# A change to a kernel

A Trainium2 kernel in Tile. Each change is traced through the code before it is run; then its result is given, and at the end why.

## The inputs

From the reference program:

~~~python
kernel_name = 'mk_decoder_postln_d2_seqx_r4_c6d460'
~~~

The reference program's inputs, by name, type and shape:

~~~text
x: float32 [4, 512, 512]
ctx_1024: float32 [4, 512, 256]
L0_attn_q_w: float32 [512, 512]
L0_attn_q_b: float32 [512]
L0_attn_k_w: float32 [512, 512]
L0_attn_k_b: float32 [512]
L0_attn_v_w: float32 [512, 512]
L0_attn_v_b: float32 [512]
L0_attn_o_w: float32 [512, 512]
L0_attn_o_b: float32 [512]
L0_xattn_in_proj_w: float32 [512, 256]
L0_xattn_conv_w: float32 [512, 1, 4]
L0_xattn_conv_b: float32 [512]
L0_xattn_x_proj_w: float32 [48, 512]
L0_xattn_dt_proj_w: float32 [512, 16]
L0_xattn_dt_proj_b: float32 [512]
L0_xattn_A_log: float32 [512, 16]
L0_xattn_D: float32 [512]
L0_ffn_w_fc: float32 [1280, 512]
L0_ffn_w_proj: float32 [512, 1280]
L1_attn_weight_qkv: float32 [768, 512]
L1_attn_weight_proj: float32 [512, 512]
L1_xattn_Wq: float32 [512, 2048]
L1_xattn_Wk: float32 [256, 2048]
L1_xattn_Wv: float32 [256, 2048]
L1_xattn_Wo: float32 [2048, 512]
L1_xattn_gq: float32 [128]
L1_xattn_gk: float32 [128]
L1_ffn_lut: float32 [16]
L1_ffn_gate_idx: int32 [1376, 512]
L1_ffn_up_idx: int32 [1376, 512]
L1_ffn_down_idx: int32 [512, 1376]
~~~

## The kernel

This version passes the check below.

~~~python
from collections import deque
from contextlib import ExitStack
import numpy as np
import concourse.bass as bass
import concourse.tile as tile
from concourse import mybir
from concourse.masks import make_identity
from concourse._compat import with_exitstack
F32 = mybir.dt.float32
F32R = mybir.dt.float32r
I32 = mybir.dt.int32
AF = mybir.ActivationFunctionType
ALU = mybir.AluOpType
AX = mybir.AxisListType
NB = 4
T = 512
D = 512
SP_QUADS = (
    (-2.321687378756357, 0.43240706918640565),
    (-1.4247363777333693, 2.702104908211726),
    (-0.0822521082478041, 3.2574703000495675),
    (1.0093577039499766, 1.1060629067889431),
)
SP_LEAD = 0.005232681294100975
FILL = dict(pre=(1, 1, 1, 1), mid=(2, 2, 1, 1), qkv=(1, 1, 0, 0), out=((1, 1), (1, 1), (0, 0), (0, 0)), rms=(1, 1, 0, 0))
F1_IN = (None, None, 0, 1)
LUT_AT = 2
MAGIC = 1597463040.0
SQ128 = 11.313708498984761
@with_exitstack
def decoder_kernel(ctx: ExitStack, tc: tile.TileContext, a: dict, out: bass.AP):
    nc = tc.nc
    V, S, G, PE, DM = nc.vector, nc.scalar, nc.gpsimd, nc.tensor, nc.sync
    def pool(name, bufs, **kw):
        return ctx.enter_context(tc.tile_pool(name=name, bufs=bufs, **kw))
    cpool = pool("c", 1)
    psa = pool("psa", 1, space=bass.MemoryType.PSUM)
    psm = pool("psm", 4, space=bass.MemoryType.PSUM)
    dram = pool("dr", 1, space=bass.MemoryType.DRAM)
    sb = pool("sb", 2)
    def mm_ps():
        return psm.tile([128, 512], F32, tag="mm", name="mmps")
    def tile2(tag, bufs, dt=F32, shape=(128, 512)):
        return sb.tile(list(shape), dt, tag=tag, name=tag, bufs=bufs)
    def tmp():
        return tile2("tmp", 5)
    ident = cpool.tile([128, 128], F32, name="ident")
    make_identity(nc, ident[:])
    ones32 = cpool.tile([128, 32], F32, name="ones32")
    V.memset(ones32[:], 1.0 / 128)
    onesN = cpool.tile([128, 128], F32, name="onesN")
    V.memset(onesN[:], 1.0)
    ones2 = cpool.tile([128, 128], F32R, name="ones2")
    V.tensor_copy(ones2[:], onesN[:])
    mask32 = cpool.tile([128, 128], F32, name="mask32")
    V.memset(mask32[:], 0.0)
    mask4 = cpool.tile([128, 4], F32, name="mask4")
    V.memset(mask4[:], 0.0)
    for j in range(4):
        V.memset(mask32[32 * j:32 * j + 32, 32 * j:32 * j + 32], 1.0)
        V.memset(mask4[32 * j:32 * j + 32, j:j + 1], 1.0)
    def cload(name, shape):
        t = cpool.tile(list(shape), F32, name="c_" + name)
        DM.dma_start(t[:], a[name])
        return t
    conv_w = cload("conv_w", (128, 4, 4))
    conv_b = cload("conv_b", (128, 4))
    dtb = cload("dt_b", (128, 4))
    Dp = cload("Dp", (128, 4))
    V.tensor_scalar(Dp[:], Dp[:], 0.5, None, ALU.mult)
    Aneg = cload("A_log", (128, 64))
    S.activation(Aneg[:], Aneg[:], AF.Exp)
    V.tensor_scalar(Aneg[:], Aneg[:], -1.0, None, ALU.mult)
    xpw = cload("x_projT", (128, 4, 128))
    bq = cload("q_b", (128, 4))
    xsc = cpool.tile([128, 1], F32, name="xsc")
    V.memset(xsc[:], 0.5)
    V.tensor_reduce(xsc[0:32, :], ident[0:32, 16:32], AX.X, ALU.add)
    V.tensor_scalar(xsc[0:32, :], xsc[0:32, :], -0.25, 0.5, ALU.mult, ALU.add)
    nbq = cpool.tile([128, 4], F32, name="nbq")
    V.tensor_scalar(nbq[:], bq[:], -1.0, None, ALU.mult)
    spc = cpool.tile([128, 4], F32, name="spc")
    for i, (qa, _) in enumerate(SP_QUADS):
        V.memset(spc[:, i:i + 1], qa)
    browt = cpool.tile([66, 512], F32R, name="browt")
    dtw = cload("dt_projT", (128, 128))
    brow = {}
    dA = []
    NDA = 2
    for i in range(NDA):
        t = cpool.tile([128, 2, 512], F32, name=f"dA{i}")
        G.memset(t[:, :, 0:1], 0.0)
        dA.append(t)
    dA_i = [0]
    gqk = cpool.tile([128, 1], F32, name="gqk")
    nguard = cpool.tile([128, 1], F32, name="nguard")
    lutb = cpool.tile([128, 16], F32, name="lutb")
    lutd = cpool.tile([128, 8], F32, name="lutd")
    def consts_brow():
        for bi, nm in enumerate(("k_b", "v_b", "o_b")):
            p0 = 32 * bi
            r0 = tmp()
            hi, lo = tile2("hh", 3, F32R), tile2("hl", 3, F32R)
            DM.dma_start(r0[0:1, :], a[nm])
            V.tensor_copy(hi[0:1, :], r0[0:1, :])
            V.tensor_tensor(lo[0:1, :], r0[0:1, :], hi[0:1, :], ALU.subtract)
            DM.dma_start(browt[p0:p0 + 1, :].bitcast(F32), hi[0:1, :].bitcast(F32))
            DM.dma_start(browt[p0 + 1:p0 + 2, :].bitcast(F32), lo[0:1, :].bitcast(F32))
            brow[nm] = (ones2[p0:p0 + 2, :], browt[p0:p0 + 2, :])
    def consts_late():
        gq = cload("gq", (128, 1))
        gk = cload("gk", (128, 1))
        V.tensor_tensor(gqk[:], gq[:], gk[:], ALU.mult)
        DM.dma_start(lutb[:], a["lut"].broadcast_to([128, 16]))
        lv = lutb[:].rearrange("p (j two) -> p j two", two=2)
        V.tensor_tensor(lutd[:], lv[:, :, 1], lv[:, :, 0], ALU.subtract)
        grow = tmp()
        DM.dma_start(grow[:, 0:128], a["gq_row"].broadcast_to([128, 128]))
        DM.dma_start(grow[:, 128:256], a["gk_row"].broadcast_to([128, 128]))
        V.tensor_tensor(grow[:, 0:128], grow[:, 0:128], grow[:, 128:256], ALU.mult)
        V.scalar_tensor_tensor(grow[:, 128:256], grow[:, 0:128], -1.0, grow[:, 0:128], ALU.mult, ALU.max)
        V.tensor_reduce(nguard[:], grow[:, 128:256], AX.X, ALU.max)
        V.tensor_scalar(nguard[:], nguard[:], -SQ128, 60.0, ALU.mult, ALU.add)
        V.tensor_scalar(nguard[:], nguard[:], 0.0, None, ALU.min)
    def dscr(name, shape, dt=F32):
        return dram.tile(list(shape), dt, name="d_" + name, tag="d_" + name)
    NCH = dict(q_w=4, k_w=4, v_w=4, o_w=4, in_w=2, wq_a=4, wkv_a=2, wp_a=4,
               Wq=16, Wk=8, Wv=8, Wo=16, gate=10, up=10, down=10)
    wsc = {k: [dscr(f"{k}{c}", (128, 2, 512)) for c in range(n)] for k, n in NCH.items()}
    wsc["gateL"] = [dscr("gateL", (128, 2, 384))]
    wsc["upL"] = [dscr("upL", (128, 2, 384))]
    wsc["downL"] = [dscr("downL", (96, 2, 512))]
    wsc["fc"] = [dscr(f"fc{c}", (128, 512)) for c in range(10)]
    wsc["pj"] = [dscr(f"pj{c}", (128, 512)) for c in range(10)]
    wsc["ctx"] = [dscr(f"ctx{c}", (128, 2, 512)) for c in range(8)]
    x1_d = [[dscr(f"x1_{b}_{k}", (128, 512)) for k in range(4)] for b in range(NB)]
    xs_d = [[dscr(f"xs_{b}_{k}", (128, 512)) for k in range(4)] for b in range(NB)]
    xo_d = [[dscr(f"xo_{b}_{k}", (128, 512)) for k in range(4)] for b in range(NB)]
    bc_d = [dscr(f"bc{b}", (32, 512)) for b in range(NB)]
    K_d = [[dscr(f"K{b}_{h}", (128, 2, 512)) for h in range(16)] for b in range(NB)]
    V_d = [[[dscr(f"V{b}_{g}_{k}", (128, 4, 129)) for k in range(4)] for g in range(4)] for b in range(NB)]
    sk_d = [[dscr(f"sk{b}_{g}", (4, 512)) for g in range(4)] for b in range(NB)]
    sq_d = [[dscr(f"sq{b}_{g}", (4, 512)) for g in range(4)] for b in range(NB)]
    rq_d = [[dscr(f"rq{b}_{g}", (4, 512)) for g in range(4)] for b in range(NB)]
    kv_d = [[dscr(f"kv{b}_{k}", (128, 256)) for k in range(4)] for b in range(NB)]
    def split_raw(src, hi, lo, p=128):
        raw = tile2("xe", 2)
        DM.dma_start(raw[:p], src)
        S.copy(hi, raw[:p])
        G.tensor_tensor(lo, raw[:p], hi, ALU.subtract)
    have = set()
    def wload(name, c, p=128, w=512, keep=True):
        t = sb.tile([128, 2, w], F32R, tag="wst", name="wst", bufs=6)
        if (name, c) in have or name in ("gate", "up", "down", "gateL", "upL", "downL"):
            DM.dma_start(t[:p].bitcast(F32), wsc[name][c])
        else:
            split_raw(a[name][c], t[:p, 0, :], t[:p, 1, :], p)
            if keep:
                G.dma_start(wsc[name][c], t[:p].bitcast(F32))
                have.add((name, c))
        return t
    tern = {}
    def tern_stats(name):
        acc = cpool.tile([128, 10], F32, name="ta_" + name)
        for c in range(10):
            raw = tile2("rb", 2)
            DM.dma_start(raw[:], a[name][c])
            S.activation(raw[:], raw[:], AF.Abs, accum_out=acc[:, c:c + 1])
        s1 = cpool.tile([128, 1], F32, name="ts_" + name)
        V.tensor_reduce(s1[:], acc[:], AX.X, ALU.add)
        ps = mm_ps()
        PE.matmul(ps[:, 0:1], onesN[:], s1[:], start=True, stop=True)
        m = cpool.tile([128, 3], F32, name="tm_" + name)
        V.tensor_scalar(m[:, 0:1], ps[:, 0:1], 1.0 / 655360.0, 1e-5, ALU.mult, ALU.max)
        V.tensor_scalar(m[:, 1:2], m[:, 0:1], 0.7, None, ALU.mult)
        V.tensor_scalar(m[:, 2:3], m[:, 1:2], -1.0, None, ALU.mult)
        tern[name] = m
    def tern_scale():
        s = cpool.tile([128, 1], F32, name="tsc")
        mf, mp = tern["fc"], tern["pj"]
        V.tensor_tensor(s[:], mf[:, 0:1], mf[:, 0:1], ALU.mult)
        V.tensor_tensor(s[:], s[:], mp[:, 0:1], ALU.mult)
        tern["all"] = s
    def tern_prep(name):
        m = tern[name]
        for c in range(10):
            for o in (0, 256):
                q = sb.tile([128, 256], F32, tag="l_leaf", name="l_leaf", bufs=4)
                lt = sb.tile([128, 256], F32, tag="l_bit", name="l_bit", bufs=4)
                raw = q[:]
                DM.dma_start(raw, a[name][c][:, o:o + 256])
                V.tensor_scalar(lt[:], raw, m[:, 2:3], None, ALU.is_lt)
                V.scalar_tensor_tensor(q[:], raw, m[:, 1:2], lt[:], ALU.is_gt, ALU.subtract)
                G.dma_start(wsc[name][c][:, o:o + 256], q[:])
    def tern_load(name, c):
        q = tile2("pt", 4, F32R)
        DM.dma_start(q[:].bitcast(F32), wsc[name][c])
        return q
    def prep_lut(name, c, p=128, w=512):
        hw = w // 2
        for o in (0, hw):
            bits = []
            for k in range(4):
                bits.append(sb.tile([128, 256], I32, tag="l_bit", name="l_bit", bufs=4))
            idx = bits[3]
            DM.dma_start(idx[:p, :hw], a[name][c][:, o:o + hw])
            for k in range(4):
                V.tensor_scalar(bits[k][:p, :hw], idx[:p, :hw], 1 << k, None, ALU.bitwise_and)
            st = []
            for j in range(8):
                t = sb.tile([128, 256], F32, tag="l_leaf", name="l_leaf", bufs=4)
                if j % 2 == 0:
                    S.activation(t[:p, :hw], bits[0][:p, :hw], AF.Identity,
                                 scale=lutd[:p, j:j + 1], bias=lutb[:p, 2 * j:2 * j + 1])
                else:
                    G.tensor_scalar(t[:p, :hw], bits[0][:p, :hw], lutd[:p, j:j + 1],
                                    lutb[:p, 2 * j:2 * j + 1], ALU.mult, ALU.add)
                cur = (t, 0)
                while st and st[-1][1] == cur[1]:
                    lo_t, lev = st.pop()
                    V.copy_predicated(lo_t[:p, :hw], bits[lev + 1][:p, :hw], cur[0][:p, :hw])
                    cur = (lo_t, lev + 1)
                st.append(cur)
            w_t = st[0][0]
            hl = sb.tile([128, 2, 256], F32R, tag="l_hl", name="l_hl", bufs=1)
            S.copy(hl[:p, 0, :hw], w_t[:p, :hw])
            G.tensor_tensor(hl[:p, 1, :hw], w_t[:p, :hw], hl[:p, 0, :hw], ALU.subtract)
            G.dma_start(wsc[name][c][:, :, o:o + hw], hl[:p, :, :hw].bitcast(F32))
    def mm3(ps, lh, ll, rh, rl, start, stop):
        PE.matmul(ps, lh, rh, start=start, stop=False)
        PE.matmul(ps, lh, rl, start=False, stop=False)
        PE.matmul(ps, ll, rh, start=False, stop=stop)
    def rsqrt(src, w, eps, post=None):
        m = sb.tile([128, 16], F32, tag="rs_m", name="rs_m", bufs=3)
        hv = sb.tile([128, 16], F32, tag="rs_h", name="rs_h", bufs=3)
        y = sb.tile([128, 16], F32, tag="rs_y", name="rs_y", bufs=4)
        t = sb.tile([128, 16], F32, tag="rs_t", name="rs_t", bufs=3)
        it = sb.tile([128, 16], I32, tag="rs_i", name="rs_i", bufs=3)
        V.tensor_scalar(m[:, :w], src, eps, None, ALU.add)
        V.tensor_scalar(hv[:, :w], m[:, :w], -0.5, None, ALU.mult)
        V.tensor_scalar(it[:, :w], m[:, :w].bitcast(I32), 1, None, ALU.logical_shift_right)
        V.tensor_scalar(y[:, :w].bitcast(I32), it[:, :w], -1.0, MAGIC, ALU.mult, ALU.add)
        for i in range(3):
            V.tensor_tensor(t[:, :w], y[:, :w], y[:, :w], ALU.mult)
            V.tensor_tensor(t[:, :w], t[:, :w], hv[:, :w], ALU.mult)
            V.scalar_tensor_tensor(y[:, :w], t[:, :w], 1.5, y[:, :w], ALU.add, ALU.mult)
        if post is not None:
            V.tensor_scalar(y[:, :w], y[:, :w], post, None, ALU.mult)
        return y
    def ln_stats(mv, k, x):
        st = sb.tile([128, 6], F32, tag="bst", name="bst", bufs=4)
        V.bn_stats(st[:], x)
        V.bn_aggr(mv[:, k, :], st[:])
    def new_mv():
        return sb.tile([128, 4, 2], F32, tag="mv", name="mv", bufs=3)
    def ln_apply(x, mv, k, r, eng):
        if eng is V:
            V.tensor_scalar(x, x, mv[:, k, 0:1], r[:, k:k + 1], ALU.subtract, ALU.mult)
        else:
            nm = sb.tile([128, 1], F32, tag="nm", name="nm", bufs=4)
            V.scalar_tensor_tensor(nm[:], mv[:, k, 0:1], -1.0, r[:, k:k + 1], ALU.mult, ALU.mult)
            if eng is S:
                S.activation(x, x, AF.Identity, scale=r[:, k:k + 1], bias=nm[:])
            else:
                G.tensor_scalar(x, x, r[:, k:k + 1], nm[:], ALU.mult, ALU.add)
    def layernorm(xr, engs=(None, None, None, None)):
        mv = new_mv()
        for tb in range(4):
            ln_stats(mv, tb, xr[:, tb, :])
        r = rsqrt(mv[:, :, 1], 4, 1e-5)
        for tb in range(4):
            ln_apply(xr[:, tb, :], mv, tb, r, engs[tb] or V)
    def ln1(x):
        mv = new_mv()
        ln_stats(mv, 0, x)
        r = rsqrt(mv[:, 0:1, 1], 1, 1e-5)
        ln_apply(x, mv, 0, r, V)
    def new_xT():
        h = sb.tile([128, 4, 512], F32R, tag="xTh", name="xTh", bufs=1)
        l = sb.tile([128, 4, 512], F32R, tag="xTl", name="xTl", bufs=1)
        return h, l
    def transpose_split(src, h, l):
        ps = mm_ps()
        for fb in range(4):
            PE.transpose(ps[:, fb * 128:(fb + 1) * 128], src[:, fb * 128:(fb + 1) * 128], ident[:])
        pv = ps[:].rearrange("p (f t) -> p f t", f=4)
        S.copy(h, pv)
        V.tensor_tensor(l, pv, h, ALU.subtract)
    def to_xT(src):
        h, l = new_xT()
        for tb in range(4):
            ts = slice(tb * 128, tb * 128 + 128)
            transpose_split(src(tb), h[:, :, ts], l[:, :, ts])
        return h, l
    def accs():
        return [psa.tile([128, 512], F32, tag=f"acc{i}", name=f"acc{i}") for i in range(4)]
    fillers = deque()
    def fill(n=1):
        for _ in range(n):
            if fillers:
                fillers.popleft()()
    ow = []
    def load_ow():
        for kb in range(4):
            if kb < 2:
                t = tile2("kt", 2, F32R, (128, 2, 512))
                hi, lo = t[:, 0, :], t[:, 1, :]
            else:
                hi, lo = tile2("qh", 2, F32R)[:], tile2("ql", 2, F32R)[:]
            split_raw(a["o_w"][kb], hi, lo)
            ow.append((hi, lo))
    def stage_A(b):
        h, l = new_xT()
        for kb in range(4):
            raw = tmp()
            DM.dma_start(raw[:], a["xT"][b, kb])
            S.copy(h[:, kb, :], raw[:])
            G.tensor_tensor(l[:, kb, :], raw[:], h[:, kb, :], ALU.subtract)
        qp = []
        for ob in range(4):
            w = wload("q_w", ob)
            ps = mm_ps()
            for kb in range(4):
                ks = slice(kb * 128, kb * 128 + 128)
                mm3(ps[:], w[:, 0, ks], w[:, 1, ks], h[:, kb, :], l[:, kb, :], kb == 0, kb == 3)
            t, e = tile2("qg", 6), tmp()
            S.activation(e[:], ps[:], AF.Relu, scale=-1.0, bias=nbq[:, ob:ob + 1])
            S.activation(e[:], e[:], AF.Exp, scale=-1.0)
            S.activation(t[:], ps[:], AF.Relu, bias=bq[:, ob:ob + 1])
            G.tensor_tensor(t[:], t[:], e[:], ALU.add)
            qp.append(t)
            yield
        kw = [wload("k_w", kb) for kb in range(4)]
        kp = []
        for tb in range(4):
            ts = slice(tb * 128, tb * 128 + 128)
            ps = mm_ps()
            PE.matmul(ps[:], *brow["k_b"], start=True, stop=False)
            for kb in range(4):
                mm3(ps[:], h[:, kb, ts], l[:, kb, ts], kw[kb][:, 0, :], kw[kb][:, 1, :], False, kb == 3)
            t, e = tile2("pt", 4), tmp()
            S.activation(e[:], ps[:], AF.Relu, scale=-1.0)
            S.activation(e[:], e[:], AF.Exp, scale=-1.0)
            V.scalar_tensor_tensor(t[:], ps[:], 0.0, e[:], ALU.max, ALU.add)
            kp.append(t)
            yield
        vw = [wload("v_w", kb) for kb in range(4)]
        vv = []
        for tb in range(4):
            ts = slice(tb * 128, tb * 128 + 128)
            ps = mm_ps()
            PE.matmul(ps[:], *brow["v_b"], start=True, stop=False)
            for kb in range(4):
                mm3(ps[:], h[:, kb, ts], l[:, kb, ts], vw[kb][:, 0, :], vw[kb][:, 1, :], False, kb == 3)
            t = tile2("sq", 4, shape=(128, 4, 129))
            S.copy(t[:, :, 0:128], ps[:].rearrange("p (g e) -> p g e", g=4))
            G.memset(t[:, :, 128:129], 1.0)
            vv.append(t)
            yield
        kvt = tile2("vh", 2, shape=(128, 4, 132))
        kvm = [kvt[:, g, :] for g in range(4)]
        for g in range(4):
            ps = mm_ps()
            gs = slice(g * 128, g * 128 + 128)
            for tb in range(4):
                PE.matmul(ps[:, 0:129], kp[tb][:, gs], vv[tb][:, g, :], start=tb == 0, stop=tb == 3)
            t = kvm[g]
            V.tensor_tensor(t[:, 0:128], ps[:, 0:128], mask32[:], ALU.mult)
            V.tensor_scalar(t[:, 128:132], mask4[:], ps[:, 128:129], None, ALU.mult)
        yield
        prev = None
        for tb in range(5):
            nxt = None
            if tb < 4:
                ts = slice(tb * 128, tb * 128 + 128)
                at = tmp()
                for hf in range(2):
                    ps = mm_ps()
                    for g2 in range(2):
                        g = 2 * hf + g2
                        PE.matmul(ps[:, g2 * 132:g2 * 132 + 132], qp[g][:, ts], kvm[g], start=True, stop=True)
                    pv = ps[:, 0:264].rearrange("p (g e) -> p g e", g=2)
                    rz = sb.tile([128, 2, 4], F32, tag="A_rz", name="A_rz", bufs=4)
                    V.tensor_scalar(rz[:], pv[:, :, 128:132], 1e-6, None, ALU.add)
                    V.reciprocal(rz[:], rz[:])
                    V.tensor_tensor(
                        at[:, hf * 256:hf * 256 + 256].rearrange("p (g h d) -> p g h d", g=2, h=4),
                        pv[:, :, 0:128].rearrange("p g (h d) -> p g h d", h=4),
                        rz[:].unsqueeze(3).broadcast_to([128, 2, 4, 32]), ALU.mult)
                nxt = (tb, at)
            if prev is not None:
                ptb, pat = prev
                ah, al = tile2("hh", 3, F32R, (128, 4, 128)), tile2("hl", 3, F32R, (128, 4, 128))
                transpose_split(pat[:], ah[:], al[:])
                xt = tile2("on", 2)
                DM.dma_start(xt[:], a["x_tok"][b][:, ptb, :])
                ps = mm_ps()
                PE.matmul(ps[:], *brow["o_b"], start=True, stop=False)
                for kb in range(4):
                    mm3(ps[:], ah[:, kb, :], al[:, kb, :], ow[kb][0], ow[kb][1], False, kb == 3)
                V.tensor_tensor(xt[:], ps[:], xt[:], ALU.add)
                ln1(xt[:])
                DM.dma_start(x1_d[b][ptb], xt[:])
            prev = nxt
            yield
    mst = {}
    def units_MP(b):
        st = {}
        def start():
            st["u"] = sb.tile([128, 4, 512], F32, tag="M_u", name="M_u", bufs=1)
            st["dt"] = sb.tile([128, 4, 512], F32, tag="M_dt", name="M_dt", bufs=1)
            st["v"] = sb.tile([128, 4, 512], F32, tag="M_v", name="M_v", bufs=1)
            mst[b] = st
        def conv(d2):
            if d2 == 0:
                start()
            u = st["u"]
            ct = [wload("ctx", 2 * b + kb) for kb in range(2)]
            w = [wload("in_w", kb) for kb in range(2)]
            for db in (2 * d2, 2 * d2 + 1):
                dsl = slice(db * 128, db * 128 + 128)
                ps = mm_ps()
                for kb in range(2):
                    mm3(ps[:], w[kb][:, 0, dsl], w[kb][:, 1, dsl], ct[kb][:, 0, :], ct[kb][:, 1, :],
                        kb == 0, kb == 1)
                pad = tile2("rms", 1, shape=(128, 516))
                G.memset(pad[:, 0:3], 0.0)
                S.copy(pad[:, 3:515], ps[:])
                c = tmp()
                V.tensor_scalar(c[:], pad[:, 0:512], conv_w[:, db, 0:1], conv_b[:, db:db + 1], ALU.mult, ALU.add)
                for j in range(1, 4):
                    V.scalar_tensor_tensor(c[:], pad[:, j:j + 512], conv_w[:, db, j:j + 1], c[:], ALU.mult, ALU.add)
                th = tmp()
                S.activation(th[:], c[:], AF.Tanh, scale=0.5)
                V.scalar_tensor_tensor(u[:, db, :], th[:], 1.0, c[:], ALU.add, ALU.mult)
        def xproj():
            u = st["u"]
            ps = mm_ps()
            for db in range(4):
                PE.matmul(ps[:], xpw[:, db, :], u[:, db, :], start=db == 0, stop=db == 3)
            xd = tile2("M_xd", 1)
            S.activation(xd[:], ps[:], AF.Identity, scale=xsc[:])
            DM.dma_start(bc_d[b][0:16, :], xd[16:32, :])
            DM.dma_start(bc_d[b][16:32, :], xd[48:64, :])
            st["xd"] = xd
        def dtp(db):
            u, dt, v, xd = st["u"], st["dt"], st["v"], st["xd"]
            dsl = slice(db * 128, db * 128 + 128)
            ps = mm_ps()
            rs = slice(32 * db, 32 * db + 16)
            PE.matmul(ps[:], dtw[rs, :], xd[rs, :], start=True, stop=True)
            e, acc = tmp(), tmp()
            S.activation(e[:], ps[:], AF.Abs, bias=dtb[:, db:db + 1])
            S.activation(e[:], e[:], AF.Exp, scale=-1.0)
            V.tensor_scalar(dt[:, db, :], ps[:], dtb[:, db:db + 1], 0.0, ALU.add, ALU.max)
            for i, (_, qb) in enumerate(SP_QUADS):
                q = tmp()
                S.activation(q[:], e[:], AF.Square, bias=spc[:, i:i + 1])
                V.scalar_tensor_tensor(acc[:], q[:], qb, e[:] if i == 0 else acc[:], ALU.add, ALU.mult)
            V.scalar_tensor_tensor(dt[:, db, :], acc[:], SP_LEAD, dt[:, db, :], ALU.mult, ALU.add)
            G.tensor_tensor(v[:, db, :], u[:, db, :], dt[:, db, :], ALU.mult)
            G.tensor_scalar(u[:, db, :], u[:, db, :], Dp[:, db:db + 1], 0.0, ALU.mult, ALU.add)
        return [lambda: conv(0), lambda: conv(1), xproj] + [lambda db=db: dtp(db) for db in range(4)]
    def stage_M(b):
        y, dt, v = mst[b]["u"], mst[b]["dt"], mst[b]["v"]
        for n2 in range(8):
            Bt = sb.tile([128, 2, 512], F32, tag="M_BC", name="M_BC", bufs=3)
            Ct = sb.tile([128, 2, 512], F32, tag="M_BC", name="M_BC", bufs=3)
            DM.dma_start(Bt[:], bc_d[b][2 * n2:2 * n2 + 2, :].rearrange("(o n) t -> o n t", o=1).broadcast_to([128, 2, 512]))
            DM.dma_start(Ct[:], bc_d[b][16 + 2 * n2:18 + 2 * n2, :].rearrange("(o n) t -> o n t", o=1).broadcast_to([128, 2, 512]))
            for db in range(4):
                da = dA[dA_i[0] % NDA]
                dA_i[0] += 1
                for j in range(2):
                    n = 2 * n2 + j
                    S.activation(da[:, j, 1:512], dt[:, db, 1:512], AF.Exp, scale=Aneg[:, db * 16 + n:db * 16 + n + 1])
                s = sb.tile([128, 2, 512], F32, tag="M_s", name="M_s", bufs=2)
                V.tensor_tensor(s[:], v[:, db:db + 1, :].broadcast_to([128, 2, 512]), Bt[:], ALU.mult)
                sf = s[:].rearrange("p n t -> p (n t)")
                V.tensor_tensor_scan(sf, da[:].rearrange("p n t -> p (n t)"), sf, 0.0, ALU.mult, ALU.add)
                V.tensor_tensor(s[:], s[:], Ct[:], ALU.mult)
                G.tensor_tensor(y[:, db, :], s[:, 0, :], y[:, db, :], ALU.add)
                G.tensor_tensor(y[:, db, :], s[:, 1, :], y[:, db, :], ALU.add)
    def stage_G(b):
        y = mst[b]["u"]
        xr = sb.tile([128, 4, 512], F32, tag="xr", name="xr", bufs=1)
        for k in range(4):
            DM.dma_start(xr[:, k, :], x1_d[b][k])
        for db in range(4):
            sg = tmp()
            S.activation(sg[:], xr[:, db, :], AF.Tanh, scale=0.5)
            V.scalar_tensor_tensor(sg[:], sg[:], 1.0, xr[:, db, :], ALU.add, ALU.mult)
            V.scalar_tensor_tensor(y[:, db, :], sg[:], 0.5, y[:, db, :], ALU.mult, ALU.mult)
        for lb in range(4):
            ps = mm_ps()
            for db in range(4):
                PE.transpose(ps[:, db * 128:db * 128 + 128], y[:, db, lb * 128:lb * 128 + 128], ident[:])
            V.tensor_tensor(xr[:, lb, :], ps[:], xr[:, lb, :], ALU.add)
        layernorm(xr, (V, S, V, G))
        return xr
    def stage_F0(xr, side):
        h, l = to_xT(lambda tb: xr[:, tb, :])
        acc = accs()
        prev = None
        for c in range(11):
            nxt = None
            if c < 10:
                w = tern_load("fc", c)
                ps = mm_ps()
                for kb in range(4):
                    ks = slice(kb * 128, kb * 128 + 128)
                    PE.matmul(ps[:], w[:, ks], h[:, kb, :], start=kb == 0, stop=False)
                    PE.matmul(ps[:], w[:, ks], l[:, kb, :], start=False, stop=kb == 3)
                r = tmp()
                S.activation(r[:], ps[:], AF.Relu)
                hh, hl = tile2("hh", 3, F32R), tile2("hl", 3, F32R)
                S.activation(hh[:], r[:], AF.Square)
                V.scalar_tensor_tensor(r[:], ps[:], 0.0, r[:], ALU.max, ALU.mult)
                V.tensor_tensor(hl[:], r[:], hh[:], ALU.subtract)
                nxt = (hh, hl, tern_load("pj", c))
            if prev is not None:
                hh, hl, wp = prev
                for tb in range(4):
                    ts = slice(tb * 128, tb * 128 + 128)
                    PE.matmul(acc[tb][:], hh[:, ts], wp[:], start=c == 1, stop=False)
                    PE.matmul(acc[tb][:], hl[:, ts], wp[:], start=False, stop=c == 10)
            prev = nxt
            if side and c >= 2:
                side.popleft()()
        while side:
            side.popleft()()
        for tb in range(4):
            V.scalar_tensor_tensor(xr[:, tb, :], acc[tb][:], tern["all"][:], xr[:, tb, :], ALU.mult, ALU.add)
        layernorm(xr, (V, S, V, G))
    def stage_L1A_qkv(b, xr):
        h, l = to_xT(lambda tb: xr[:, tb, :])
        wq = [wload("wq_a", kb) for kb in range(4)]
        wkv = [wload("wkv_a", c) for c in range(2)]
        qs = []
        for tb in range(4):
            ts = slice(tb * 128, tb * 128 + 128)
            psq = mm_ps()
            for kb in range(4):
                mm3(psq[:], h[:, kb, ts], l[:, kb, ts], wq[kb][:, 0, :], wq[kb][:, 1, :], kb == 0, kb == 3)
            psk = mm_ps()
            for kb in range(4):
                c, o = kb // 2, (kb % 2) * 256
                mm3(psk[:, 0:256], h[:, kb, ts], l[:, kb, ts], wkv[c][:, 0, o:o + 256], wkv[c][:, 1, o:o + 256],
                    kb == 0, kb == 3)
            q = tile2("pt", 4)
            S.copy(q[:], psq[:])
            if tb % 2 == 0:
                own = tile2("rb", 2, shape=(128, 2, 256))
            S.copy(own[:, tb % 2, :], psk[:, 0:256])
            if b < NB - 1:
                S.dma_start(kv_d[b][tb], own[:, tb % 2, :])
            qs.append((q, own[:, tb % 2, :]))
        return qs
    def load_kv(b, tb):
        kvs = []
        for j in range(b):
            if (tb * b + j) % 2 == 0:
                kvl[0] = tile2("qg", 6, shape=(128, 2, 256))
            t = kvl[0][:, (tb * b + j) % 2, :]
            DM.dma_start(t, kv_d[j][tb])
            kvs.append(t)
        return kvs
    kvl = [None]
    def stage_L1A_att(b, tbs, qs):
        n, m = b + 1, len(tbs)
        kvs = [load_kv(b, tb) + [qs[tb][1]] for tb in tbs]
        sc = sb.tile([128, 2, 4, 16], F32, tag="L_sc", name="L_sc", bufs=2)
        for j in range(n):
            for i, tb in enumerate(tbs):
                pr = tile2("qh", 2)
                q4 = qs[tb][0][:].rearrange("p (k r d) -> p k r d", k=4, r=4)
                kj = kvs[i][j][:, 0:128].rearrange("p (k d) -> p k d", k=4).unsqueeze(2).broadcast_to([128, 4, 4, 32])
                V.tensor_tensor(pr[:].rearrange("p (k r d) -> p k r d", k=4, r=4), q4, kj, ALU.mult)
                V.tensor_reduce(sc[:, i, j, :], pr[:].rearrange("p (h d) -> p h d", h=16), AX.X, ALU.add)
        mx = sb.tile([128, 2, 16], F32, tag="L_mx", name="L_mx", bufs=2)
        sm = sb.tile([128, 2, 16], F32, tag="L_sm", name="L_sm", bufs=2)
        def over_j(dst, op):
            if n == 1:
                V.tensor_copy(dst[:, :m, :], sc[:, :m, 0, :])
            else:
                V.tensor_tensor(dst[:, :m, :], sc[:, :m, 0, :], sc[:, :m, 1, :], op)
                for j in range(2, n):
                    V.tensor_tensor(dst[:, :m, :], dst[:, :m, :], sc[:, :m, j, :], op)
        over_j(mx, ALU.max)
        s = sc[:, :m, :n, :]
        V.tensor_tensor(s, s, mx[:, :m, :].unsqueeze(2).broadcast_to([128, m, n, 16]), ALU.subtract)
        S.activation(s, s, AF.Exp, scale=float(1.0 / np.sqrt(32.0)))
        over_j(sm, ALU.add)
        V.reciprocal(sm[:, :m, :], sm[:, :m, :])
        V.tensor_tensor(s, s, sm[:, :m, :].unsqueeze(2).broadcast_to([128, m, n, 16]), ALU.mult)
        os_ = []
        for i in range(m):
            o = tile2("on", 2)
            for j in range(n):
                dst = o if j == 0 else tile2("qh", 2)
                pj = sc[:, i, j, :].rearrange("p (k r) -> p k r", k=4).unsqueeze(3).broadcast_to([128, 4, 4, 32])
                vj = kvs[i][j][:, 128:256].rearrange("p (k d) -> p k d", k=4).unsqueeze(2).broadcast_to([128, 4, 4, 32])
                V.tensor_tensor(dst[:].rearrange("p (k r d) -> p k r d", k=4, r=4), pj, vj, ALU.mult)
                if j > 0:
                    G.tensor_tensor(o[:], dst[:], o[:], ALU.add)
            os_.append(o)
        return os_
    def stage_L1A_out(b, tbs, os_, xr):
        ohl = []
        for o in os_:
            oh, ol = tile2("hh", 3, F32R, (128, 4, 128)), tile2("hl", 3, F32R, (128, 4, 128))
            transpose_split(o[:], oh[:], ol[:])
            ohl.append((oh, ol))
        wp = [wload("wp_a", kb) for kb in range(4)]
        for tb, (oh, ol) in zip(tbs, ohl):
            ps = mm_ps()
            for kb in range(4):
                mm3(ps[:], oh[:, kb, :], ol[:, kb, :], wp[kb][:, 0, :], wp[kb][:, 1, :], kb == 0, kb == 3)
            V.tensor_tensor(xr[:, tb, :], ps[:], xr[:, tb, :], ALU.add)
    def rms_rows(sqs, dst):
        ps = mm_ps()
        for j in range(4):
            PE.matmul(ps[32 * j:32 * j + 32, :], ones32[:], sqs[j][:], start=True, stop=True)
        t = tile2("rms", 1)
        S.copy(t[:], ps[:])
        S.dma_start(dst, t[0:128:32, :])
    def unit_KV(b, g):
        ct = [wload("ctx", 2 * b + kb) for kb in range(2)]
        wk = [wload("Wk", 2 * g + kb) for kb in range(2)]
        sqs = []
        for hd in range(4):
            hs = slice(hd * 128, hd * 128 + 128)
            ps = mm_ps()
            for kb in range(2):
                mm3(ps[:], wk[kb][:, 0, hs], wk[kb][:, 1, hs], ct[kb][:, 0, :], ct[kb][:, 1, :], kb == 0, kb == 1)
            sq = tile2("sq", 4)
            S.activation(sq[:], ps[:], AF.Square)
            sqs.append(sq)
            kt = tile2("kt", 2, F32R, (128, 2, 512))
            S.copy(kt[:, 0, :], ps[:])
            V.tensor_tensor(kt[:, 1, :], ps[:], kt[:, 0, :], ALU.subtract)
            DM.dma_start(K_d[b][4 * g + hd], kt[:].bitcast(F32))
        wv = [wload("Wv", 2 * g + kb) for kb in range(2)]
        for kvb in range(4):
            ks = slice(kvb * 128, kvb * 128 + 128)
            ps = mm_ps()
            for kb in range(2):
                mm3(ps[:], ct[kb][:, 0, ks], ct[kb][:, 1, ks], wv[kb][:, 0, :], wv[kb][:, 1, :], kb == 0, kb == 1)
            t = tile2("vh", 2, shape=(128, 4, 132))[:, :, 0:129]
            S.copy(t[:, :, 0:128], ps[:].rearrange("p (g e) -> p g e", g=4))
            G.memset(t[:, :, 128:129], 1.0)
            S.dma_start(V_d[b][g][kvb], t[:])
            if kvb == 0:
                rms_rows(sqs, sk_d[b][g])
    def units_KV(b):
        return [lambda g=g: unit_KV(b, g) for g in range(4)]
    LOOK = 6
    def stage_X(b, xr, hook=None):
        for k in range(4):
            DM.dma_start(xs_d[b][k], xr[:, k, :])
        h, l = to_xT(lambda tb: xr[:, tb, :])
        acc = accs()
        qg, rks, sqs, qn = {}, {}, {}, {}
        def proj(i):
            g, hd = i // 4, i % 4
            ps = mm_ps()
            w = wload("Wq", i)
            for kb in range(4):
                ks = slice(kb * 128, kb * 128 + 128)
                mm3(ps[:], w[:, 0, ks], w[:, 1, ks], h[:, kb, :], l[:, kb, :], kb == 0, kb == 3)
            sq = tile2("sq", 4)
            S.activation(sq[:], ps[:], AF.Square)
            sqs[i] = sq
            t = tile2("qg", 6)
            S.activation(t[:], ps[:], AF.Identity, scale=gqk[:])
            qg[i] = t
            if hd == 3:
                rms_rows([sqs[4 * g + j] for j in range(4)], sq_d[b][g])
                cq = sb.tile([128, 16], F32, tag="cq", name="cq", bufs=2)
                DM.dma_start(cq[:], sq_d[b][g][:].rearrange("h (p c) -> (h p) c", c=16))
                r = rsqrt(cq[:], 16, 1e-5)
                DM.dma_start(rq_d[b][g][:].rearrange("h (p c) -> (h p) c", c=16), r[:])
                ck = sb.tile([128, 16], F32, tag="ck", name="ck", bufs=2)
                DM.dma_start(ck[:], sk_d[b][g][:].rearrange("h (k p) -> p (h k)", p=128))
                rk = sb.tile([128, 16], F32, tag="rk", name="rk", bufs=3)
                V.tensor_copy(rk[:], rsqrt(ck[:], 16, 1e-5, post=1.0 / SQ128)[:])
                rks[g] = rk
        def norm(i):
            g, hd = i // 4, i % 4
            rb = tile2("rb", 2)
            DM.dma_start(rb[:], rq_d[b][g][hd:hd + 1, :].broadcast_to([128, 512]))
            t = qg.pop(i)
            V.tensor_tensor(t[:], t[:], rb[:], ALU.mult)
            qh, ql = tile2("qh", 2, F32R), tile2("ql", 2, F32R)
            S.copy(qh[:], t[:])
            G.tensor_tensor(ql[:], t[:], qh[:], ALU.subtract)
            qn[i] = (qh, ql)
        def score(i):
            g, hd = i // 4, i % 4
            kt = tile2("kt", 2, F32R, (128, 2, 512))
            DM.dma_start(kt[:].bitcast(F32), K_d[b][i])
            qh, ql = qn.pop(i)
            pt = []
            for kvb in range(4):
                ks = slice(kvb * 128, kvb * 128 + 128)
                ps = mm_ps()
                mm3(ps[:], kt[:, 0, ks], kt[:, 1, ks], qh[:], ql[:], True, True)
                p = tile2("pt", 4)
                S.activation(p[:], ps[:], AF.Exp, scale=rks[g][:, 4 * hd + kvb:4 * hd + kvb + 1], bias=nguard[:])
                pt.append(p)
            return pt
        def pv(i, pt):
            g, hd = i // 4, i % 4
            vt = tile2("vh", 2, shape=(128, 4, 132))[:, :, 0:129]
            for k in range(4):
                DM.dma_start(vt[:, k, :], V_d[b][g][k][:, hd, :])
            on = tile2("on", 2)
            for q2 in range(2):
                ps = mm_ps()
                for j in range(2):
                    qs = slice((2 * q2 + j) * 128, (2 * q2 + j) * 128 + 128)
                    for kvb in range(4):
                        PE.matmul(ps[:, j * 129:j * 129 + 129], pt[kvb][:, qs], vt[:, kvb, :],
                                  start=kvb == 0, stop=kvb == 3)
                pv_ = ps[:, 0:258].rearrange("p (i e) -> p i e", i=2)
                rz = sb.tile([128, 2, 1], F32, tag="X_rz", name="X_rz", bufs=4)
                V.reciprocal(rz[:], pv_[:, :, 128:129])
                V.tensor_tensor(on[:, q2 * 256:q2 * 256 + 256].rearrange("p (i e) -> p i e", i=2),
                                pv_[:, :, 0:128], rz[:].broadcast_to([128, 2, 128]), ALU.mult)
            return on
        def trn(on):
            oh, ol = tile2("hh", 3, F32R, (128, 4, 128)), tile2("hl", 3, F32R, (128, 4, 128))
            transpose_split(on[:], oh[:], ol[:])
            return oh, ol
        def wo(i, o2):
            oh, ol = o2
            w = wload("Wo", i)
            for tb in range(4):
                mm3(acc[tb][:], oh[:, tb, :], ol[:, tb, :], w[:, 0, :], w[:, 1, :], i == 0, i == 15)
        for i in range(4):
            proj(i)
        fill(FILL["rms"][b])
        for i in range(4, LOOK):
            proj(i)
        norm(0)
        on = None
        for i in range(16):
            pt = score(i)
            o2 = trn(on) if i else None
            if i + LOOK < 16:
                proj(i + LOOK)
            if i + 1 < 16:
                norm(i + 1)
            if hook is not None and i == 11:
                hook()
            if i:
                wo(i - 1, o2)
            on = pv(i, pt)
        wo(15, trn(on))
        return acc
    def stage_X_end(b, acc):
        for tb in range(4):
            t = tile2("xe", 2)
            DM.dma_start(t[:], xs_d[b][tb])
            V.tensor_tensor(t[:], acc[tb][:], t[:], ALU.add)
            ln1(t[:])
            DM.dma_start(xo_d[b][tb], t[:])
    def stage_F1(b):
        def get(tb):
            t = tile2("xe", 2)
            DM.dma_start(t[:], xo_d[b][tb])
            return t[:]
        h, l = to_xT(get)
        yield
        acc = accs()
        prev = None
        for c in range(12):
            nxt = None
            if c < 11:
                last = c == 10
                m = 96 if last else 128
                sfx, cc = ("L", 0) if last else ("", c)
                pss = []
                for nm in ("gate", "up"):
                    w = wload(nm + sfx, cc, w=4 * m)
                    ps = mm_ps()
                    for kb in range(4):
                        ks = slice(kb * m, kb * m + m)
                        mm3(ps[:m, :], w[:, 0, ks], w[:, 1, ks], h[:, kb, :], l[:, kb, :], kb == 0, kb == 3)
                    pss.append(ps)
                s = tmp()
                S.activation(s[:m, :], pss[0][:m, :], AF.Tanh, scale=0.5)
                V.scalar_tensor_tensor(s[:m, :], s[:m, :], 1.0, pss[0][:m, :], ALU.add, ALU.mult)
                V.tensor_tensor(s[:m, :], s[:m, :], pss[1][:m, :], ALU.mult)
                hh, hl = tile2("hh", 3, F32R), tile2("hl", 3, F32R)
                S.copy(hh[:m, :], s[:m, :])
                V.tensor_tensor(hl[:m, :], s[:m, :], hh[:m, :], ALU.subtract)
                nxt = (hh, hl, wload("down" + sfx, cc, p=m), m)
            if prev is not None:
                hh, hl, wd, m = prev
                for tb in range(4):
                    ts = slice(tb * 128, tb * 128 + 128)
                    mm3(acc[tb][:], hh[:m, ts], hl[:m, ts], wd[:m, 0, :], wd[:m, 1, :], c == 1, c == 11)
            prev = nxt
            yield
        if b == NB - 1:
            xr = sb.tile([128, 4, 512], F32, tag="xr", name="xr", bufs=1)
            for tb in range(4):
                DM.dma_start(xr[:, tb, :], xo_d[b][tb])
            for tb in range(4):
                V.scalar_tensor_tensor(xr[:, tb, :], acc[tb][:], 0.5, xr[:, tb, :], ALU.mult, ALU.add)
            layernorm(xr, (V, S, G, V))
            ts_ = [xr[:, tb, :] for tb in range(4)]
        for tb in range(4):
            if b < NB - 1:
                t = tile2("xe", 2)
                DM.dma_start(t[:], xo_d[b][tb])
                V.scalar_tensor_tensor(t[:], acc[tb][:], 0.5, t[:], ALU.mult, ALU.add)
                ln1(t[:])
                src = t[:]
            else:
                src = ts_[tb]
            DM.dma_start(out[b * 512 + tb * 128:b * 512 + tb * 128 + 128, :], src)
    mp = deque(units_MP(0))
    consts_brow()
    gens = stage_A(0)
    for i in range(13):
        next(gens)
        if mp and i >= 1:
            mp.popleft()()
    load_ow()
    consts_late()
    tern_stats("fc")
    tern_stats("pj")
    tern_scale()
    tern_prep("fc")
    tern_prep("pj")
    for b in range(1, NB):
        nxt = stage_A(b)
        for i in range(5):
            next(gens, None)
            next(nxt)
        next(gens, None)
        for i in range(8):
            next(nxt)
        gens = nxt
    for _ in gens:
        pass
    stage_M(0)
    luts = [(nm, c, 128, 512) for c in range(10) for nm in ("gate", "up", "down")]
    luts += [("gateL", 0, 128, 384), ("upL", 0, 128, 384), ("downL", 0, 96, 512)]
    for b in range(NB):
        fillers.extend(units_KV(b))
    xr = stage_G(0)
    for b in range(NB):
        fill(FILL["pre"][b])
        stage_F0(xr, deque(units_MP(b + 1)) if b + 1 < NB else deque())
        fill(FILL["mid"][b])
        qs = stage_L1A_qkv(b, xr)
        f1 = stage_F1(F1_IN[b]) if F1_IN[b] is not None else iter(())
        fill(FILL["qkv"][b])
        if b == LUT_AT:
            for x in luts:
                prep_lut(*x)
        for _ in range(3):
            next(f1, None)
        for k, tbs in enumerate(((0, 1), (2, 3))):
            os_ = stage_L1A_att(b, tbs, qs)
            for _ in range(4):
                next(f1, None)
            stage_L1A_out(b, tbs, os_, xr)
            fill(FILL["out"][b][k])
        layernorm(xr, (V, S, V, G))
        for _ in f1:
            pass
        last = stage_F1(NB - 2) if b == NB - 1 else None
        acc = stage_X(b, xr, None if last is None else lambda: next(last))
        if b + 1 < NB:
            stage_M(b + 1)
            xr = stage_G(b + 1)
        stage_X_end(b, acc)
    f1 = stage_F1(NB - 1)
    for _ in range(11):
        next(last)
    next(f1)
    for _ in last:
        pass
    for _ in f1:
        pass
def _kmajor(wT):
    return wT.reshape(-1, 128, wT.shape[1])
def _layout(i):
    def oblk(wT, nblk):
        return wT.reshape(4, 128, nblk, 128).transpose(2, 1, 0, 3).reshape(nblk, 128, 512)
    def col4(v):
        return v.reshape(4, 128).T
    d = {}
    x = i["x"]
    d["x_tok"] = x.reshape(4, 4, 128, 512).transpose(0, 2, 1, 3)
    d["xT"] = x.transpose(0, 2, 1).reshape(4, 4, 128, 512)
    d["ctx"] = i["ctx_1024"].transpose(0, 2, 1).reshape(8, 128, 512)
    d["q_w"] = oblk(i["L0_attn_q_w"].T, 4)
    for k in "kvo":
        d[k + "_w"] = _kmajor(i[f"L0_attn_{k}_w"].T)
        d[k + "_b"] = i[f"L0_attn_{k}_b"].reshape(1, 512)
    d["q_b"] = col4(i["L0_attn_q_b"])
    d["in_w"] = _kmajor(i["L0_xattn_in_proj_w"].T)
    d["conv_w"] = i["L0_xattn_conv_w"].reshape(4, 128, 4).transpose(1, 0, 2)
    d["conv_b"] = col4(i["L0_xattn_conv_b"])
    xp, dt_ = i["L0_xattn_x_proj_w"], range(16)
    d["x_projT"] = xp[[*dt_, *range(16, 32), *dt_, *range(32, 48), *dt_, *range(32, 48), *dt_, *range(32, 48)]].T.reshape(4, 128, 128).transpose(1, 0, 2)
    d["dt_projT"] = np.zeros((4, 32, 128), np.float32)
    d["dt_projT"][:, 0:16, :] = i["L0_xattn_dt_proj_w"].reshape(4, 128, 16).transpose(0, 2, 1)
    d["dt_projT"] = d["dt_projT"].reshape(128, 128)
    d["dt_b"] = col4(i["L0_xattn_dt_proj_b"])
    d["A_log"] = i["L0_xattn_A_log"].reshape(4, 128, 16).transpose(1, 0, 2).reshape(128, 64)
    d["Dp"] = col4(i["L0_xattn_D"])
    d["fc"] = oblk(i["L0_ffn_w_fc"].T, 10)
    d["pj"] = _kmajor(i["L0_ffn_w_proj"].T)
    wqkv = i["L1_attn_weight_qkv"].reshape(4, 6, 32, 512)
    d["wq_a"] = _kmajor(wqkv[:, 0:4].reshape(512, 512).T)
    kv = np.concatenate([wqkv[:, 4].reshape(128, 512), wqkv[:, 5].reshape(128, 512)], 0).T
    d["wkv_a"] = kv.reshape(2, 2, 128, 256).transpose(0, 2, 1, 3).reshape(2, 128, 512)
    d["wp_a"] = _kmajor(i["L1_attn_weight_proj"].T)
    def grp(w):
        kb = w.shape[0] // 128
        return w.reshape(kb, 128, 4, 512).transpose(2, 0, 1, 3).reshape(4 * kb, 128, 512)
    d["Wq"] = oblk(i["L1_xattn_Wq"], 16)
    d["Wk"] = grp(i["L1_xattn_Wk"])
    d["Wv"] = grp(i["L1_xattn_Wv"])
    d["Wo"] = _kmajor(i["L1_xattn_Wo"])
    d["gq"] = i["L1_xattn_gq"].reshape(128, 1)
    d["gk"] = i["L1_xattn_gk"].reshape(128, 1)
    d["gq_row"] = i["L1_xattn_gq"].reshape(1, 128)
    d["gk_row"] = i["L1_xattn_gk"].reshape(1, 128)
    d["lut"] = i["L1_ffn_lut"].reshape(1, 16)
    for nm in ("gate", "up"):
        w = i[f"L1_ffn_{nm}_idx"].T
        d[nm] = oblk(w[:, :1280], 10)
        d[nm + "L"] = w[:, 1280:].reshape(4, 128, 96).transpose(1, 0, 2).reshape(1, 128, 384)
    w = i["L1_ffn_down_idx"].T
    d["down"] = w[:1280].reshape(10, 128, 512)
    d["downL"] = w[1280:].reshape(1, 96, 512)
    return d
def kernel(**inputs):
    import concourse.bacc as _bacc
    import concourse.tile as _tile
    from concourse.bass_utils import run_bass_kernel_spmd as _run
    arrays = {"in_" + k: np.ascontiguousarray(v)
              for k, v in _layout({k: np.asarray(v) for k, v in inputs.items()}).items()}
    nc = _bacc.Bacc("TRN2", target_bir_lowering=False, num_devices=1)
    args = {k[3:]: nc.dram_tensor(k, v.shape, mybir.dt.from_np(v.dtype), kind="ExternalInput").ap()
            for k, v in arrays.items()}
    o = nc.dram_tensor("out_0", (2048, 512), F32, kind="ExternalOutput").ap()
    with _tile.TileContext(nc) as tc:
        decoder_kernel(tc, args, o)
    r = _run(nc, [arrays], core_ids=[0])
    return np.asarray(r.results[0]["out_0"]).reshape(4, 512, 512)
~~~

## The check

Each version is built for the chip and then run in the instruction-level simulator with its race detector on. The run must end, and the outputs must be finite and agree with the reference within bounds. A version can fail by a data race, a semaphore race, a deadlock, NaN or inf, wrong values, a read of memory that it has not written, or a refusal by the build. The simulator fills memory that was never written with NaN and refuses most reads of bytes that still belong to an earlier tile. Tile gives a tile its slot at its first write; tiles of one tag take their slots in the order in which the code first writes them, while other ready work may be reordered; a deadlock over slots is found when the kernel is built.

## Change 1, to the kernel above

~~~diff
--- before.py
+++ after.py
@@ -22,7 +22,7 @@
     (1.0093577039499766, 1.1060629067889431),
 )
 SP_LEAD = 0.005232681294100975
-FILL = dict(pre=(1, 1, 1, 1), mid=(2, 2, 1, 1), qkv=(1, 1, 0, 0), out=((1, 1), (1, 1), (0, 0), (0, 0)), rms=(1, 1, 0, 0))
+FILL = dict(A=((2,), (2,), (2,)), pre=(1, 1, 1, 1), mid=(2, 2, 1, 1), qkv=(1, 0, 0, 0), out=((1, 1), (0, 0), (0, 0), (0, 0)), rms=(1, 1, 0, 0))
 F1_IN = (None, None, 0, 1)
 LUT_AT = 2
 MAGIC = 1597463040.0
@@ -303,8 +303,9 @@
     def load_ow():
         for kb in range(4):
             if kb < 2:
-                t = tile2("kt", 2, F32R, (128, 2, 512))
-                hi, lo = t[:, 0, :], t[:, 1, :]
+                if kb == 0:
+                    t = sb.tile([128, 4, 512], F32R, tag="xr", name="ow", bufs=1)
+                hi, lo = t[:, 2 * kb, :], t[:, 2 * kb + 1, :]
             else:
                 hi, lo = tile2("qh", 2, F32R)[:], tile2("ql", 2, F32R)[:]
             split_raw(a["o_w"][kb], hi, lo)
@@ -821,6 +822,8 @@
             else:
                 src = ts_[tb]
             DM.dma_start(out[b * 512 + tb * 128:b * 512 + tb * 128 + 128, :], src)
+    for b in range(NB):
+        fillers.extend(units_KV(b))
     mp = deque(units_MP(0))
     consts_brow()
     gens = stage_A(0)
@@ -843,14 +846,14 @@
         next(gens, None)
         for i in range(8):
             next(nxt)
+            if i in FILL["A"][b - 1]:
+                fill(1)
         gens = nxt
     for _ in gens:
         pass
     stage_M(0)
     luts = [(nm, c, 128, 512) for c in range(10) for nm in ("gate", "up", "down")]
     luts += [("gateL", 0, 128, 384), ("upL", 0, 128, 384), ("downL", 0, 96, 512)]
-    for b in range(NB):
-        fillers.extend(units_KV(b))
     xr = stage_G(0)
     for b in range(NB):
         fill(FILL["pre"][b])
~~~

### Trace

1. The diff, hunk by hunk.
 - `FILL` gains `A=((2,), (2,), (2,))`; `qkv` goes from (1,1,0,0) to (1,0,0,0), and `out[1]` from (1,1) to (0,0).
 - `load_ow` puts kb 0 and 1 in one `[128, 4, 512]` F32R tile under tag `xr` (bufs=1), named "ow", instead of two `kt` tiles.
 - `fillers.extend(units_KV(b))` moves ahead of the stage A code.
 - The inner `range(8)` loop of stage A calls `fill(1)` after trip 2.
 - The old extend loop goes.

2. Are all K/V units done before `stage_X(b)` reads `K_d[b]`, `V_d[b]` and `sk_d[b]`? There are 16 units, four per b. Stage A runs 3. For b=0: pre 1, mid 2, qkv 1, out 2 gives 9 before `stage_X(0)`, and rms makes 10. For b=1: pre 1, mid 2 gives 13, where 8 are needed; rms makes 14. For b=2: pre 1, mid 1 gives 16, where 12 are needed. For b=3 all 16 are done. Every write of K, V and `sk_d` is still emitted before its read.

3. Where does the new fill fall? `stage_A` yields 4 times for q, 4 for k, 4 for v, once for kvm, then 5 times for the output. The first five `next(nxt)` cover q 0..3 and k tb 0. Trips 0, 1 and 2 cover k tb 1, 2 and 3. The fill comes there, before `vw` is loaded and before any `sq` tile of the new `vv`. Trips 3..6 are v, and trip 7 is `kvt`.

4. The older generator stood at yield 13. Five `next(gens, None)` plus one more give it the tb trips 0..4 and its end. So its `kvt` (tag `vh`, 2 slots) and its `vv` (tag `sq`, 4 slots) have all their readers emitted before the fill.

5. Can the inserted unit starve a tag? `unit_KV` takes `wst`: ct 2, wk 2, wv 2, six at once with bufs=6. The four `kw` tiles had their last read at k tb 3, emitted earlier, so they free without waiting on the unit. The next `vw` loads need ct, wk and wv slots whose readers are all within the unit. `sq` takes 4 of 4, read by `rms_rows` at kvb 0, and the new `vv` follows. `vh` turns over 4 times through 2 slots, each released by its `S.dma_start`; `kvt` follows. `pt` (kp) and `qg` (qp) stay live, but the unit touches neither. No wait runs backwards in emission order.

6. Would `kt` have been a problem? The o_w weights live until the end of `stage_A(3)`, and the unit allocates four `kt` tiles over 2 slots. With `ow` out of `kt` both slots are free. kb 2 and 3 remain in `qh` and `ql`, and `unit_KV` uses neither tag.

7. Is `xr` free for `ow`? Its first other use is in `stage_G(0)`, emitted after `for _ in gens` exhausts stage A. That tile's first write waits for the release of `ow`, which depends on o_w matmuls emitted earlier that need nothing from `stage_G`. One tile against one slot, in order. `stage_M(0)` does not take `xr`.

8. Indices in `load_ow`: kb=0 writes planes 0 and 1; kb=1 writes planes 2 and 3 of the same `t`, still bound. All four planes are written through `S.copy` and `G.tensor_tensor` before `ow[kb]` is read. The slices are 128 by 512, contiguous, F32R in SBUF, legal for ScalarE, GpSimd and the matmul. The slot is 4·512·4 = 8192 bytes, the same as the F32 `xr`, so the pool does not grow.

9. Does a unit in stage A read something not yet made? `ctx` 0 and 1 were loaded by `conv(0)` for b=0, so they are in `have` and come from `wsc`, whose store is tracked by Tile. `Wk` and `Wv` are split on first touch, then stored. `ones32` is set at the top. `rms` with 1 slot was last used by `conv(1)`, popped at i=2 of the opening 13 trips.

10. PSUM: the unit uses `mm` tiles one at a time from 4; the `psa` accumulators are not open in stage A. The Trainium skill asks that engines be kept apart by bank; each `mm` tile is its own bank and Tile orders its accesses.

11. Names: the extend runs after `unit_KV`, `units_KV` and `fillers` are defined. `FILL["A"][b - 1]` is indexed 0..2 and each entry is a tuple, so `i in (2,)` is legal. `fill` is not called in the opening loop.

12. Weighing: the riskiest access is the `ow` tile in `xr`, closed by `stage_G(0)` following the exhausted generators; next comes the six-deep `wst` use, closed by the fill sitting after k tb 3. No fault was met, so a pass is forecast.

Verdict before the run: it passes the check (chance of passing: 92 in 100).

### Result

The version passed the check.

## Why change 1 passed

A near version deadlocked:

~~~text
DeadlockException: Deadlock detected!
Tile xe_1932 (needed by I-1933, InstDMACopy from kernel.py::148) is waiting for a slot of tag 'xe' (without tag= or offset=, a tile's tag is its name) of pool 'sb' (bufs=2); all of that tag's slots are held by xe_1868, xe_1874.
Tile xr_4033 (needed by I-4034, InstDMACopy from kernel.py::489) is waiting for a slot of tag 'xr' (without tag= or offset=, a tile's tag is its name) of pool 'sb' (bufs=1); all of that tag's slots are held by ow_1079.
[cut]
~~~

From that version to this one:

~~~diff
--- before.py
+++ after.py
@@ -23,5 +23,5 @@
 )
 SP_LEAD = 0.005232681294100975
-FILL = dict(A=((1,), (1,), (1,)), pre=(1, 1, 1, 1), mid=(2, 2, 1, 1), qkv=(1, 0, 0, 0), out=((1, 1), (0, 0), (0, 0), (0, 0)), rms=(1, 1, 0, 0))
+FILL = dict(A=((2,), (2,), (2,)), pre=(1, 1, 1, 1), mid=(2, 2, 1, 1), qkv=(1, 0, 0, 0), out=((1, 1), (0, 0), (0, 0), (0, 0)), rms=(1, 1, 0, 0))
 F1_IN = (None, None, 0, 1)
 LUT_AT = 2
~~~

The riskiest spot is the unit inserted into a running `stage_A`. The `kw` tiles hold four of the six `wst` slots until the matmuls of k `tb` 3. In code order `unit_KV` writes two `ct` tiles and two `wk` tiles ahead of its first `mm_ps()` tile, whose first matmul reads `wk[0]`.

The first five `next(nxt)` calls end at k `tb` 0; trips 0, 1 and 2 emit k `tb` 1, 2 and 3. With `A=((2,), (2,), (2,))` the unit therefore follows the last reader of `kw`, and its `wk` tiles get slots.

The near version, with `(1,)`, inserted the unit after k `tb` 2. `ct` took the last two `wst` slots, so `wk` waited on `kw`. The last read of `kw` is k `tb` 3, whose `mm` tile comes behind the unit's `mm` tiles, and the first of those waits on `wk`. That closes a circle.

The rule that decides it is stated with the check: tiles of one tag are first written in code order. The message fits. The two `xe` holders are likely the raw tiles of the `wk` loads, whose `S.copy` had no `wst` slot, with `xe_1932` a later `split_raw`. `xr_4033` waits on `ow_1079` because stage A never finishes. The message is cut before any `wst` or `mm` line.

On a chip. No chip run of this version is shown, and a pass in the simulator leaves that open.

The trace in hindsight. The forecast was right. Step 5 decided it, with step 3: `kw` had its "last read at k tb 3, emitted earlier", and trips 0 to 2 are k `tb` 1 to 3. The near version moves only that trip number and deadlocks.

Recounted: 3 units in stage A, 9 before `stage_X(0)`, 10 after rms, 13 and 14 for b=1, 16 for b=2; `ow` is 4·512·4 = 8192 bytes. 

Step 7's question over `xr`, which step 12 ranked as the first risk, is settled by the pass: the near run's `xr_4033` line is a follow-on of the unfinished stage A. No step rested on left-out lines.

To carry over. When a unit of work is inserted between the yields of a generator, list the tiles the generator still has to read and check that the unit's tags, counted in slots, do not need them; include the shared PSUM tag, whose code order can put the releasing read behind the unit.
